# A change to a kernel

A Trainium2 kernel in raw Bass for eight cores. Each change is traced through the code before it is run; then its result is given, and at the end why.

## The inputs

From the reference program:

~~~python
kernel_name = 'mk_adj_resnorm_d1_adj_256_132656'
_drawn_inputs = setup_inputs
def setup_inputs(seed: int = 0):
    np.random.seed(seed)
    _w = jnp.asarray
    def _rec_inputs():
        import jax
        import jax.numpy as jnp
        _gk = jax.random.key(seed)
        x = -0.0005207 + 1.001 * jax.random.normal(jax.random.fold_in(_gk, 1), (8192, 256), jnp.float32)
        _w = (1.0 + jnp.arange(8192, dtype=jnp.float32)) ** -0.5
        _w = _w / _w.mean()
        _pij = jnp.clip(0.000488281 * _w[:, None] * _w[None, :], 0.0, 1.0)
        _a = jax.random.uniform(jax.random.fold_in(_gk, 2), (8192, 8192)) < _pij
        adj = _a.astype(jnp.int32)
        return x, adj
    x, adj = _rec_inputs()
    def _L0_gnn_setup():
        import jax, jax.numpy as jnp
        import numpy as np
        N, IN_DIM, OUT_DIM = (8192, 256, 256)
        NEG_INF = -1000000000.0
        key = jax.random.key(seed)
        k1, k2, k3, k4 = jax.random.split(key, 4)
        X = jax.random.normal(k1, (N, IN_DIM), dtype=jnp.float32)
        A = jax.random.randint(k2, (N, N), 0, 2).astype(jnp.int32)
        W_fc = jax.random.normal(k3, (IN_DIM, OUT_DIM), dtype=jnp.float32) * (1.0 / np.sqrt(IN_DIM))
        b_fc = jnp.zeros((OUT_DIM,), dtype=jnp.float32)
        w_att = jax.random.normal(k4, (2 * OUT_DIM,), dtype=jnp.float32) * (1.0 / np.sqrt(2 * OUT_DIM))
        b_att = jnp.zeros((), dtype=jnp.float32)
        return {'X': X, 'A': A, 'W_fc': W_fc, 'b_fc': b_fc, 'w_att': w_att, 'b_att': b_att}
    _L0_gnn_all = _L0_gnn_setup()
    _L0_gnn_in = {k: v for k, v in _L0_gnn_all.items() if k in ('W_fc', 'b_fc', 'w_att', 'b_att', )}
    del _L0_gnn_all
    return {
        "x": x,
        "adj": adj,
        "L0_gnn_W_fc": _L0_gnn_in["W_fc"],
        "L0_gnn_b_fc": _L0_gnn_in["b_fc"],
        "L0_gnn_w_att": _L0_gnn_in["w_att"],
        "L0_gnn_b_att": _L0_gnn_in["b_att"],
    }
def setup_inputs(seed=0):
    import zlib
    import numpy as np
    out = dict(_drawn_inputs(seed))
    spreads = {'L0_gnn_b_fc': (0.0, 0.1)}
    factors = {}
    for name, (base, spread) in spreads.items():
        noise = np.random.default_rng([zlib.crc32(name.encode()), seed]).standard_normal(out[name].shape)
        drawn = base * np.exp(spread * noise) if base else spread * noise
        out[name] = jnp.asarray(drawn.astype(out[name].dtype))
    for name, factor in factors.items():
        out[name] = (out[name] * factor).astype(out[name].dtype)
    return out
~~~

## The kernel

This version passes the check below. Parts that the changes do not touch are left out, as marked.

~~~python
from contextlib import ExitStack
from math import e as EULER, log
import numpy as np
import concourse.bass as bass
from concourse import mybir
F32 = mybir.dt.float32
F16 = mybir.dt.float16
BF16 = mybir.dt.bfloat16
I32 = mybir.dt.int32
ALU = mybir.AluOpType
ACT = mybir.ActivationFunctionType
AX = mybir.AxisListType
CORES = 8
P = 128
N = 8192
D = 256
KD = D // P
ATT = 2 * KD
WT_COLS = tuple(ATT + k * (D + 1) for k in range(KD + 1))
E1 = D + 1
GS = E1 + 1
ROWS = N // CORES
HALVES = 2
IT = ROWS // HALVES // P
RT = HALVES * IT
HW = IT * P
JT = 4
NB = N // P // JT
NT = NB * JT
CW = JT * HW
XW = JT * D
SIDE = 384
SEG_BLOCKS = (1, 1, 2, 3, 3, 3, 3)
SEGS = len(SEG_BLOCKS)
SEG_START = tuple(sum(SEG_BLOCKS[:s]) for s in range(SEGS + 1))
LAST_BLOCKS = 3
TRANSPOSE_STEP, PROJECT_STEP = 1, 3
RAW, MSK, GR = 5, 6, 4
CHUNKS = [(b, h) for b in range(NB - LAST_BLOCKS) for h in range(HALVES)]
CHUNKS += [(b, h) for h in range(HALVES) for b in range(NB - LAST_BLOCKS, NB)]
NCH = len(CHUNKS)
AT = {c: n for n, c in enumerate(CHUNKS)}
OPENED = {AT[(b, 0)]: b for b in range(NB)}
PARTS = 2
WARM_UP, WARM_ON = 23, 24
SOURCE_SLOT, BIAS_SLOT, SUM_SLOT, GUARD_SLOT, FOLD_SLOT = 6, 14, 9, 25, 26
ROW_LOADS_AFTER = 10
CONSTANTS = 12
EPS = 1e-5
NEG_INF = -1.0e9
SCALE = 2.0 ** 10
TINY = 2.0 ** -60
RANGE_MAX, SCORE_MAX, W_MAX, VAR_MAX = 8.0, 1024.0, 2.0, 1.0e30
G_MAX, G_MIN, G_SRC, G_W, G_CONST, G_RANGE, G_ROWS = range(7)
GUARDS = G_ROWS + RT
def segment_of(b):
    return max(s for s in range(SEGS) if SEG_START[s] <= b)
def score_slot(q):
    s = segment_of(q)
    first, slots = AT[(SEG_START[s - 1], 0)], 2 * SEG_BLOCKS[s - 1]
    return first + min(q - SEG_START[s], max(0, slots - 3))
def top_slot(s):
    return score_slot(SEG_START[s + 1] - 1)
SPREAD_AT = (None, 1, 3, 6, 11, 17, 24)
SPREAD_BANK = (0, 0, 1, 4, 2, 3, 5)
SPREADS = {n: s for s, n in enumerate(SPREAD_AT) if s}
TOTAL_BANKS = (6, 7)
SCORED_IN = {n: [q for q in range(1, NB) if score_slot(q) == n] for n in range(NCH)}
TOP_STARTS = {top_slot(s): s for s in range(1, SEGS)}
def build(nc, x_nodes, adjT, WT, W, b_fc, b_att, out):
    with ExitStack() as ctx:
        def sb(name, shape, dt=F32):
            return ctx.enter_context(nc.sbuf_tensor(name, shape, dt))
        def sem(name):
            return ctx.enter_context(nc.semaphore(name))
        x_all = sb("x_all", [P, NT, D])
        G = sb("G", [P, GR * JT, 2, GS], F16)
        raw = sb("raw", [P, RAW, CW], I32)
        mask = sb("mask", [P, MSK, CW], F16)
        xb = sb("xb", [P, RT, D])
        y = sb("y", [P, RT, D])
        Zf = sb("Zf", [P, IT, E1 + 3])
        ZT = sb("ZT", [P, 2, D])
        Wsb = sb("Wsb", [P, KD, D])
        att_WT = sb("att_WT", [P, ATT + KD * (D + 1)])
        wcol = sb("wcol", [P, 2 * KD, P])
        wd = sb("wd", [P, D + 1])
        ws = sb("ws", [P, D + 1])
        bx = sb("bx", [P, D])
        batt = sb("batt", [P, 1])
        ones = sb("ones", [P, P])
        ident = sb("ident", [P, P])
        diag = sb("diag", [P, P])
        junk_dve = sb("junk_dve", [P, 2, D], BF16)
        junk_src = sb("junk_src", [P, 2, D], BF16)
        xsum = sb("xsum", [P, JT, D])
        prior = sb("prior", [P, E1])
        s_dst = sb("s_dst", [P, NT])
# ... lines 99 to 107 left out
        guard = sb("guard", [P, G_ROWS])
# ... lines 109 to 112 left out
        flag = sb("flag", [P, 1], I32)
# ... lines 114 to 121 left out
        warm16 = sb("warm16", [P, P], F16)
        step_bias = sb("step_bias", [P, 1])
        banks = ctx.enter_context(nc.psum_tensor("banks", [P, 8, 512], F32))
        wt_in = [sem("wt_in0"), sem("wt_in1")]
        w_in, b_in = sem("w_in"), sem("b_in")
        raw0_in = [sem("raw0_in0"), sem("raw0_in1")]
        x_in = [sem(f"x_in{b}") for b in range(NB)]
        raw_in = [sem(f"raw_in{s}") for s in range(RAW)]
# ... lines 130 to 132 left out
        top_part_set, diag_set, top_mm, top_set = sem("top_part_set"), sem("diag_set"), sem("top_mm"), sem("top_set")
# ... lines 134 to 136 left out
        mask0_set, mask_set = sem("mask0_set"), sem("mask_set")
        mm_done, tile_done = sem("mm_done"), sem("tile_done")
        rescaled = [sem("rescaled0"), sem("rescaled1")]
        xsum_set, fold_set, prior_mm, prior_set = sem("xsum_set"), sem("fold_set"), sem("prior_mm"), sem("prior_set")
        xb_set, guard_set, checked = sem("xb_set"), sem("guard_set"), sem("checked")
# ... lines 142 to 149 left out
        fast, slow = Finish("fast"), Finish("slow")
# ... lines 151 to 154 left out
        def mask_made(n, part=PARTS - 1):
            return mask_set, (n - 1) * PARTS + part + 1
        def raw_there(n):
            return raw_in[n % RAW], 16 * (n // RAW + (n % RAW > 0))
        def mask_part(part):
            return slice(part * CW // PARTS, (part + 1) * CW // PARTS)
        def bank(r):
            return banks[:, r, :]
        def side(r):
            return banks[:, r, SIDE:SIDE + P]
        def g_slot(b):
            return G[:, b % GR * JT:(b % GR + 1) * JT, :, :]
        def block_done(b):
            return AT[(b, 1)] + 1
# ... lines 169 to 175 left out
        def transpose_sums(pe, f, r):
            pe.wait_ge(f.zf_set, r + 1)
            for k in range(KD):
                last = nc.tensor.transpose(bank(r)[:, k * P:(k + 1) * P], Zf[:, r % IT, k * P:(k + 1) * P], ident[:, :])
            last.then_inc(f.zt_mm, 1)
        def transposed(act, f, r):
            act.wait_ge(f.zt_mm, r + 1)
            if r >= 2:
                act.wait_ge(f.y_mm, r - 1)
            nc.scalar.activation(ZT[:, r % 2, :], bank(r)[:, 0:D], ACT.Copy).then_inc(f.zt_set, 1)
        def y_bank(r):
            return bank(r)[:, D:2 * D]
        def project(pe, f, r):
            pe.wait_ge(f.zt_set, r + 1)
            for k in range(KD):
                last = nc.tensor.matmul(y_bank(r), ZT[:, r % 2, k * P:(k + 1) * P], Wsb[:, k, :], start=(k == 0), stop=(k == KD - 1))
            last.then_inc(f.y_mm, 1)
        def reciprocal(dve, f, r):
            dve.wait_ge(f.zf_set, r + 1)
            nc.vector.reciprocal(rden[:, r:r + 1], Zf[:, r % IT, D:E1]).then_inc(f.rden_set, 1)
# ... lines 196 to 200 left out
        def moments(dve, f, r):
            dve.wait_ge(f.y_set, r + 1)
            nc.vector.bn_stats(stats[:, r, :], y[:, r, :]).then_inc(f.stats_set, 1)
        def deviation(dve, f, r):
            dve.wait_ge(f.stats_set, r + 1)
            nc.vector.bn_aggr(mv[:, r, :], stats[:, r, :]).then_inc(f.mv_set, 1)
        def end_of(dve, f, r):
            residual(dve, f, r)
            moments(dve, f, r)
            deviation(dve, f, r)
# ... lines 211 to 215 left out
        def on_act(r):
            return IT <= r < RT - 1
        def mean_shift(pool, f, r):
            pool.wait_ge(f.rstd_set, r + 1)
            nc.gpsimd.tensor_scalar(shift_out[:, r:r + 1], mv[:, r, 0:1], rstd[:, r:r + 1], -1.0, ALU.mult, ALU.mult)\
              .then_inc(f.shift_set, 1)
        def normalise_act(act, f, r):
            act.wait_ge(f.shift_set, r - IT + 1)
            nc.scalar.activation(y[:, r, :], y[:, r, :], ACT.Identity, bias=shift_out[:, r:r + 1],
                                 scale=rstd[:, r:r + 1]).then_inc(f.out_act, 1)
        def normalise_dve(dve, f, r):
            dve.wait_ge(f.rstd_set, r + 1)
            nc.vector.tensor_scalar(y[:, r, :], y[:, r, :], mv[:, r, 0:1], rstd[:, r:r + 1],
                                    ALU.subtract, ALU.mult).then_inc(f.out_dve, 1)
        def store(sp, f, r0, r1, done):
            on_dve = sum(not on_act(r) for r in range(r1))
            if any(not on_act(r) for r in range(r0, r1)):
                sp.wait_ge(f.out_dve, on_dve)
            if r1 > on_dve and any(on_act(r) for r in range(r0, r1)):
                sp.wait_ge(f.out_act, r1 - on_dve)
            sp.dma_start(out[:, r0 * D:r1 * D], y[:, r0:r1, :].rearrange("p r d -> p (r d)")).then_inc(done, 16)
        block = ctx.enter_context(nc.Block())
        @block.sync
        def _(sp):
            def load_nodes(q):
                sp.dma_start(x_all[:, q * JT:(q + 1) * JT, :], x_nodes[q].rearrange("p (t d) -> p t d", t=JT))\
                  .then_inc(x_in[q], 16)
            for k, (c0, c1) in enumerate(((0, WT_COLS[1]), (WT_COLS[1], WT_COLS[2]))):
                sp.dma_start(att_WT[:, c0:c1], WT[:, c0:c1]).then_inc(wt_in[k], 16)
            load_nodes(0)
            for n, (b, h) in enumerate(CHUNKS):
                if n:
                    for q in SCORED_IN[n]:
                        load_nodes(q)
                if n == RAW:
                    sp.wait_ge(mask0_set, JT)
                elif n > RAW:
                    sp.wait_ge(*mask_made(n - RAW))
                if n == 0:
                    for part in range(2):
                        at = slice(part * CW // 2, (part + 1) * CW // 2)
                        sp.dma_start(raw[:, 0, at], adjT[b, h, :, at]).then_inc(raw0_in[part], 16)
                    for q in SCORED_IN[0]:
                        load_nodes(q)
                else:
                    sp.dma_start(raw[:, n % RAW, :], adjT[b, h]).then_inc(raw_in[n % RAW], 16)
                if n == ROW_LOADS_AFTER:
                    sp.dma_start(Wsb[:, :, :], W.rearrange("p (k d) -> p k d", k=KD)).then_inc(w_in, 16)
                    sp.dma_start(bx[:, :], b_fc.to_broadcast([P, D])).then_inc(b_in, 16)
                    sp.dma_start(batt[:, :], b_att.to_broadcast([P, 1])).then_inc(b_in, 16)
            store(sp, fast, 0, IT, stored)
            store(sp, fast, IT, RT - 2, stored)
            store(sp, fast, RT - 2, RT - 1, stored)
            store(sp, fast, RT - 1, RT, stored)
            sp.wait_ge(flag_set, 1)
            again = sp.value_load(flag[0:1, 0:1], min_val=0, max_val=1)
            sp.wait_ge(stored, 16 * 4)
            with sp.If(again == 0):
                for h in range(HALVES):
                    for step in range(2 * NB):
                        n = 2 * NB * h + step
                        if n >= 2:
                            sp.wait_ge(gen_raw_used, n - 1)
                        sp.dma_start(raw[:, n % 2, :], adjT[step % NB, h]).then_inc(gen_raw_in[n % 2], 16)
                store(sp, slow, 0, RT, gen_stored)
                sp.wait_ge(gen_stored, 16)
        @block.gpsimd
        def _(pool):
            nc.gpsimd.memset(ones[:, :], 1.0).then_inc(const_set, 1)
            nc.gpsimd.memset(ident[:, :], 0.0).then_inc(const_set, 1)
            pool.wait_ge(const_set, 2)
            nc.gpsimd.affine_select(out=ident[:, :], in_=ident[:, :], compare_op=ALU.not_equal, fill=1.0,
                                    base=0, pattern=[[-1, P]], channel_multiplier=1).then_inc(ident_set, 1)
            nc.gpsimd.memset(step_bias[:, :], -100.0).then_inc(const_set, 1)
            nc.gpsimd.memset(euler[:, :], EULER).then_inc(const_set, 1)
            nc.gpsimd.memset(mhalf[:, :], -0.5).then_inc(const_set, 1)
            nc.gpsimd.memset(prior[:, D:E1], N * TINY).then_inc(const_set, 1)
            for column, bound in ((G_MAX, SCORE_MAX), (G_MIN, SCORE_MAX), (G_SRC, SCORE_MAX),
                                  (G_W, W_MAX), (G_CONST, SCORE_MAX), (G_RANGE, RANGE_MAX)):
                nc.gpsimd.memset(limit[:, column:column + 1], bound).then_inc(const_set, 1)
            pool.wait_ge(const_set, CONSTANTS)
            for s in range(1, SEGS):
                pool.wait_ge(drop_set, s)
                nc.gpsimd.tensor_tensor(rescale[:, s:s + 1], euler[:, 0:1], top_drop[:, s:s + 1], ALU.pow)\
                  .then_inc(rescale_set, 1)
                pool.wait_ge(above_set, s)
                for b in range(SEG_START[s], SEG_START[s + 1]):
                    of_block = slice(b * JT, (b + 1) * JT)
                    nc.gpsimd.tensor_tensor(e[:, of_block], euler[:, :], above[:, of_block], ALU.pow).then_inc(e_set, 1)
            for r in range(RT):
                inverse_deviation(pool, fast, r)
                if on_act(r):
                    mean_shift(pool, fast, r)
            pool.wait_ge(flag_set, 1)
            with pool.If(pool.value_load(flag[0:1, 0:1], min_val=0, max_val=1) == 0):
                for h in range(HALVES):
                    pool.wait_ge(gen_top_set, h + 1)
                    nc.gpsimd.partition_all_reduce(gen_peak, gen_top, P, bass.bass_isa.ReduceOp.max).then_inc(gen_max, 1)
                    for r in range(h * IT, (h + 1) * IT):
                        inverse_deviation(pool, slow, r)
                        if on_act(r):
                            mean_shift(pool, slow, r)
        @block.scalar
        def _(act):
            def exponentials():
                act.wait_ge(shift_set, 1)
                nc.scalar.activation(e[:, 0:JT], s_dst[:, 0:JT], ACT.Exp, bias=shift[:, 0:1]).then_inc(e_set, 1)
            def high(b):
                act.wait_ge(x_in[b], 16)
                act.wait_ge(e_set, b + 1)
                if b >= GR:
                    act.wait_ge(mm_done, block_done(b - GR))
                for t in range(JT):
                    j = b * JT + t
                    nc.scalar.activation(g_slot(b)[:, t, 0, 0:D], x_all[:, j, :], ACT.Copy, scale=e[:, j:j + 1])\
                      .then_inc(hi_set, 1)
            def rescale_high(s):
                act.wait_ge(rescale_set, s)
                act.wait_ge(mm_done, block_done(SEG_START[s] - 1))
                for r in range(IT, RT):
                    nc.scalar.activation(bank(r)[:, 0:E1], bank(r)[:, 0:E1], ACT.Copy, scale=rescale[:, s:s + 1])\
                      .then_inc(rescaled[1], 1)
            def to_mask(n):
                act.wait_ge(*raw_there(n))
                if n >= MSK:
                    act.wait_ge(mm_done, n - MSK + 1)
                for part in range(PARTS):
                    at = mask_part(part)
                    nc.scalar.activation(mask[:, n % MSK, at], raw[:, n % RAW, at], ACT.Sigmoid, bias=step_bias[:, 0:1],
                                         scale=200.0).then_inc(mask_set, 1)
            act.wait_ge(const_set, CONSTANTS)
            nc.scalar.activation(warm[:, :], step_bias[:, :], ACT.Exp)
            exponentials()
            high(0)
            for n, (b, h) in enumerate(CHUNKS):
                if n:
                    to_mask(n)
                if n in OPENED and b and b in SEG_START:
                    rescale_high(segment_of(b))
                if n + 1 in OPENED:
                    high(OPENED[n + 1])
                if n == NCH - 2:
                    for r in range(2):
                        transposed(act, fast, r)
            for r in range(2, RT):
                transposed(act, fast, r)
                if on_act(r - 2):
                    normalise_act(act, fast, r - 2)
            normalise_act(act, fast, RT - 2)
            act.wait_ge(flag_set, 1)
            with act.If(act.value_load(flag[0:1, 0:1], min_val=0, max_val=1) == 0):
                for n in range(HALVES * NB):
                    act.wait_ge(gen_diff, n + 1)
                    if n:
                        act.wait_ge(gen_mm, n)
                    nc.scalar.activation(gen_probs, gen_diffs, ACT.Exp).then_inc(gen_p, 1)
                    if n % NB == NB - 1:
                        rows = range(n // NB * IT, (n // NB + 1) * IT)
                        for r in rows:
                            transposed(act, slow, r)
                        for r in rows:
                            if on_act(r):
                                normalise_act(act, slow, r)
        @block.vector
        def _(dve):
            def scores(q):
                dve.wait_ge(x_in[q], 16)
                if q:
                    dve.wait_ge(wvec_set, 1)
                    vector = wd[:, 0:D]
                else:
                    dve.wait_ge(wvec_mm, 1)
                    vector = bank(6)[:, 0:D]
                for t in range(q * JT, (q + 1) * JT):
                    if t >= 2:
                        dve.wait_ge(score_set, t - 1)
                    nc.vector.tensor_tensor_reduce(out=junk_dve[:, t % 2, :], in0=x_all[:, t, :], in1=vector, scale=1.0,
                                                   scalar=0.0, op0=ALU.mult, op1=ALU.add,
                                                   accum_out=s_dst[:, t:t + 1]).then_inc(score_set, 1)
            def start_top(s):
                dve.wait_ge(score_set, SEG_START[s + 1] * JT)
                nc.vector.tensor_reduce(top_part[:, s:s + 1], s_dst[:, 0:SEG_START[s + 1] * JT], AX.X, ALU.max).then_inc(top_part_set, 1)
                dve.wait_ge(top_part_set, s + 1)
                if s:
                    dve.wait_ge(top_mm, s)
                else:
                    dve.wait_ge(ident_set, 1)
                nc.vector.tensor_scalar(diag[:, :], ident[:, :], top_part[:, s:s + 1], None, ALU.mult).then_inc(diag_set, 1)
            def finish_top(s):
                dve.wait_ge(top_mm, s + 1)
                nc.vector.tensor_reduce(top[:, s:s + 1], side(SPREAD_BANK[s]), AX.X, ALU.max).then_inc(top_set, 1)
                dve.wait_ge(top_set, s + 1)
                if s == 0:
                    nc.vector.tensor_scalar(shift[:, 0:1], top[:, 0:1], -1.0, log(SCALE), ALU.mult, ALU.add).then_inc(shift_set, 1)
                    return
                tiles = slice(SEG_START[s] * JT, SEG_START[s + 1] * JT)
                nc.vector.tensor_tensor(top_drop[:, s:s + 1], top[:, s - 1:s], top[:, s:s + 1], ALU.subtract).then_inc(drop_set, 1)
                nc.vector.tensor_scalar(above[:, tiles], s_dst[:, tiles], top[:, s:s + 1], log(SCALE), ALU.subtract, ALU.add)\
                  .then_inc(above_set, 1)
# ... lines 415 to 433 left out
            def source_score(r):
                if r == 0:
                    dve.wait_ge(wvec_set, 2)
                if r >= 2:
                    dve.wait_ge(src_set, r - 1)
                nc.vector.tensor_tensor_reduce(out=junk_src[:, r % 2, :], in0=x_all[:, r, :], in1=ws[:, 0:D], scale=1.0,
                                               scalar=0.0, op0=ALU.mult, op1=ALU.add,
                                               accum_out=s_src[:, r:r + 1]).then_inc(src_set, 1)
            def add_block(q):
                if q == 1:
                    first = x_all[:, 0:JT, :]
                else:
                    dve.wait_ge(xsum_set, q - 1)
                    first = xsum[:, :, :]
                nc.vector.tensor_tensor(xsum[:, :, :], first, x_all[:, q * JT:(q + 1) * JT, :], ALU.add).then_inc(xsum_set, 1)
            def fold():
                dve.wait_ge(xsum_set, NB - 1)
                nc.vector.tensor_tensor(xsum[:, 0:2, :], xsum[:, 0:2, :], xsum[:, 2:4, :], ALU.add).then_inc(xsum_set, 1)
                dve.wait_ge(xsum_set, NB)
                nc.vector.tensor_tensor(xsum[:, 0, :], xsum[:, 0, :], xsum[:, 1, :], ALU.add).then_inc(fold_set, 1)
            def keep_prior():
                dve.wait_ge(prior_mm, 1)
                for k, r in enumerate(TOTAL_BANKS):
                    nc.vector.tensor_scalar(prior[:, k * P:(k + 1) * P], side(r), TINY, None, ALU.mult).then_inc(prior_set, 1)
            def guard_parts():
                dve.wait_ge(top_set, SEGS)
                nc.vector.tensor_copy(guard[:, G_MAX:G_MAX + 1], top[:, SEGS - 1:SEGS]).then_inc(guard_set, 1)
                nc.vector.tensor_reduce(guard[:, G_MIN:G_MIN + 1], s_dst[:, :], AX.X, ALU.min, negate=True).then_inc(guard_set, 1)
                dve.wait_ge(src_set, RT)
                nc.vector.tensor_reduce(guard[:, G_SRC:G_SRC + 1], s_src[:, :], AX.X, ALU.max,
                                        apply_absolute_value=True).then_inc(guard_set, 1)
                dve.wait_ge(w_in, 16)
                nc.vector.tensor_reduce(guard[:, G_W:G_W + 1], Wsb[:, :, :].rearrange("p k d -> p (k d)"), AX.X,
                                        ALU.max, apply_absolute_value=True).then_inc(guard_set, 1)
                for c, value in enumerate((wd[:, D:D + 1], ws[:, D:D + 1], batt[:, :])):
                    nc.vector.tensor_copy(wtop[:, c:c + 1], value).then_inc(checked, 1)
                dve.wait_ge(checked, 3)
                nc.vector.tensor_reduce(guard[:, G_CONST:G_CONST + 1], wtop[:, 0:3], AX.X, ALU.max,
                                        apply_absolute_value=True).then_inc(guard_set, 1)
                dve.wait_ge(guard_set, 5)
                nc.vector.tensor_tensor(guard[:, G_RANGE:G_RANGE + 1], guard[:, G_MAX:G_MAX + 1], guard[:, G_MIN:G_MIN + 1],
                                        ALU.add).then_inc(guard_set, 1)
                dve.wait_ge(guard_set, 6)
                nc.vector.tensor_tensor(within[:, 0:G_ROWS], guard[:, 0:G_ROWS], limit[:, 0:G_ROWS], ALU.is_le).then_inc(checked, 1)
            def rows_held():
                dve.wait_ge(fast.mv_set, RT)
                nc.vector.tensor_scalar(within[:, G_ROWS:GUARDS], mv[:, :, 1], VAR_MAX, None, ALU.is_le).then_inc(checked, 1)
                dve.wait_ge(checked, 5)
                nc.vector.tensor_reduce(held[:, :], within[:, :], AX.X, ALU.min).then_inc(held_set, 1)
            def raise_flag():
                dve.wait_ge(held_mm, 1)
                nc.vector.tensor_scalar(flag[:, :], bank(0)[:, 0:1], P - 0.5, None, ALU.is_ge).then_inc(flag_set, 1)
            def sums(r):
                dve.wait_ge(tile_done, r + 1)
                if r >= IT:
                    dve.wait_ge(fast.zt_mm, r - IT + 1)
                    dve.wait_ge(fast.rden_set, r - IT + 1)
                nc.vector.tensor_tensor(Zf[:, r % IT, 0:E1], prior[:, :], bank(r)[:, 0:E1], ALU.add).then_inc(fast.zf_set, 1)
            nc.vector.memset(warm16[:, :], 0.0).then_inc(warm_set, 1)
            dve.wait_ge(const_set, 1)
            dve.wait_ge(wt_in[0], 16)
            for c in range(ATT):
                nc.vector.tensor_scalar(wcol[:, c, :], ones[:, :], att_WT[:, c:c + 1], None, ALU.mult).then_inc(wcol_set, 1)
            scores(0)
            start_top(0)
            for t in range(JT):
                if t == 1:
                    finish_top(0)
                dve.wait_ge(raw0_in[t // 2], 16)
                at = slice(t * HW, (t + 1) * HW)
                nc.vector.tensor_scalar(mask[:, 0, at], raw[:, 0, at], 0, None, ALU.is_gt).then_inc(mask0_set, 1)
            low(0)
            nc.vector.tensor_copy(wd[:, :], bank(6)[:, 0:D + 1]).then_inc(wvec_set, 1)
            dve.wait_ge(wvec_mm, 2)
            nc.vector.tensor_copy(ws[:, :], bank(7)[:, 0:D + 1]).then_inc(wvec_set, 1)
            for n, (b, h) in enumerate(CHUNKS):
                if n in SPREADS:
# ... lines 511 to 520 left out
                if 0 <= n - SOURCE_SLOT < RT:
                    source_score(n - SOURCE_SLOT)
                if n == BIAS_SLOT:
                    dve.wait_ge(b_in, 32)
                if 0 <= n - BIAS_SLOT < RT:
                    r = n - BIAS_SLOT
                    nc.vector.tensor_tensor(xb[:, r, :], x_all[:, r, :], bx[:, :], ALU.add).then_inc(xb_set, 1)
                if 1 <= n - SUM_SLOT < NB:
                    add_block(n - SUM_SLOT)
                if n == GUARD_SLOT:
                    guard_parts()
                if n == FOLD_SLOT:
                    fold()
                if n == FOLD_SLOT + 1:
                    keep_prior()
            dve.wait_ge(prior_set, 2)
            dve.wait_ge(const_set, CONSTANTS)
            for r in range(IT):
                sums(r)
                reciprocal(dve, fast, r)
            dve.wait_ge(xb_set, RT)
            for r in range(IT):
                end_of(dve, fast, r)
# ... lines 544 to 555 left out
            normalise_dve(dve, fast, RT - 1)
            raise_flag()
            dve.wait_ge(flag_set, 1)
            with dve.If(dve.value_load(flag[0:1, 0:1], min_val=0, max_val=1) == 0):
                done = [0]
                def step(instruction):
                    done[0] += 1
                    instruction.then_inc(gen_step, 1)
                    dve.wait_ge(gen_step, done[0])
                def tile(ap, t):
                    return ap[:, t * HW:(t + 1) * HW]
                step(nc.vector.tensor_scalar(s_src[:, :], s_src[:, :], ws[:, D:D + 1], None, ALU.add))
                step(nc.vector.tensor_scalar(s_dst[:, :], s_dst[:, :], wd[:, D:D + 1], None, ALU.add))
                for h in range(HALVES):
# ... lines 570 to 578 left out
                    for s in range(2 * NB):
# ... lines 580 to 582 left out
                        dve.sem_inc(gen_raw_used, 1)
                        for t in range(JT):
                            step(nc.vector.tensor_scalar(tile(gen_score, t), gen_src[:, 0:HW],
                                                         s_dst[:, b * JT + t:b * JT + t + 1], batt[:, 0:1], ALU.add, ALU.add))
                        step(nc.vector.tensor_tensor(gen_score, gen_score, gen_on, ALU.mult))
                        step(nc.vector.tensor_scalar(gen_on, gen_on, 1.0, -NEG_INF, ALU.subtract, ALU.mult))
                        if s > NB:
# ... lines 590 to 604 left out
                    for r in range(h * IT, (h + 1) * IT):
                        step(nc.vector.tensor_copy(Zf[:, r % IT, 0:D], bank(r % IT)[:, 0:D]))
                        nc.vector.tensor_copy(Zf[:, r % IT, D:E1], bank(IT + r % IT)[:, 0:1]).then_inc(slow.zf_set, 1)
                        reciprocal(dve, slow, r)
                    for r in range(h * IT, (h + 1) * IT):
                        end_of(dve, slow, r)
                        if not on_act(r):
                            normalise_dve(dve, slow, r)
        @block.tensor
        def _(pe):
            def warm_up(count):
                for _ in range(count):
                    nc.tensor.matmul(bank(5)[:, 0:P], warm16[:, :], warm16[:, :], start=True, stop=True)
            def broadcast_top(s):
                pe.wait_ge(diag_set, s + 1)
                nc.tensor.matmul(side(SPREAD_BANK[s]), ones[:, :], diag[:, :], start=(s == 0), stop=True, skip_group_check=True).then_inc(top_mm, 1)
            def total_nodes():
                pe.wait_ge(fold_set, 1)
                for k, r in enumerate(TOTAL_BANKS):
                    last = nc.tensor.matmul(side(r), ones[:, :], xsum[:, 0, k * P:(k + 1) * P], start=False, stop=True, skip_group_check=True)
                last.then_inc(prior_mm, 1)
            def product(n, t, i, part):
                b, h = CHUNKS[n]
                at = t * HW + i * P
                return nc.tensor.matmul(bank(h * IT + i)[:, 0:E1], mask[:, n % MSK, at:at + P], g_slot(b)[:, t, part, 0:E1],
                                        start=(b == 0 and t == 0 and part == 0),
                                        stop=(b + 1 in SEG_START and t == JT - 1 and part == 1), skip_group_check=True)
            def first_products():
                for t in range(JT):
                    pe.wait_ge(mask0_set, t + 1)
                    for part, (column_set, part_set) in enumerate(((den_hi_set, hi_set), (den_set, g_set))):
                        pe.wait_ge(column_set, 1)
                        pe.wait_ge(part_set, t + 1)
                        for i in range(IT):
                            last = product(0, t, i, part)
                last.then_inc(mm_done, 1)
            def products(n):
                b, h = CHUNKS[n]
                s = segment_of(b)
                opens, last_block = b == SEG_START[s], b == NB - 1
                if n == 1:
                    pe.wait_ge(wvec_set, 2)
                if n - 1 in SPREADS:
                    pe.wait_ge(top_set, SPREADS[n - 1] + 1)
                if n == AT[(NB - LAST_BLOCKS, HALVES - 1)]:
                    pe.wait_ge(prior_set, 2)
                if h == 0:
                    pe.wait_ge(den_set, b + 1)
                pairs = [(t, i) for t in range(JT) for i in range(IT)]
                if last_block:
                    half = JT // 2
                    pairs = [(t, i) for t in range(half) for i in range(IT)] + [(t, i) for i in range(IT) for t in range(half, JT)]
                for t, i in pairs:
                    if h == 0 and (i == 0 or last_block):
                        pe.wait_ge(g_set, b * JT + t + 1)
                    if i == 0 and t % (JT // PARTS) == 0:
                        pe.wait_ge(*mask_made(n, t * PARTS // JT))
                    if opens and s and t == 0:
                        pe.wait_ge(rescaled[h], IT * (s - 1) + i + 1)
                    for part in range(2):
                        last = product(n, t, i, part)
                    if last_block and t == JT - 1:
                        last.then_inc(tile_done, 1)
                        if h == HALVES - 1:
                            between_tiles(i)
                    if n >= NCH - LAST_BLOCKS and i == IT - 1 and not last_block:
                        between_chunks(JT * (n - (NCH - LAST_BLOCKS)) + t)
                if not last_block:
                    last.then_inc(mm_done, 1)
            def between_chunks(step):
                if step == 0:
                    pe.wait_ge(w_in, 16)
                if 0 <= step - PROJECT_STEP < IT:
                    project(pe, fast, step - PROJECT_STEP)
                if 0 <= step - TRANSPOSE_STEP < IT:
                    transpose_sums(pe, fast, step - TRANSPOSE_STEP)
# ... lines 681 to 687 left out
            for k in range(2 * KD):
                pe.wait_ge(wcol_set, k + 1)
                pe.wait_ge(wt_in[k % KD], 16)
                last = nc.tensor.matmul(bank(6 + k // KD)[:, 0:D + 1], wcol[:, k, :],
                                        att_WT[:, WT_COLS[k % KD]:WT_COLS[k % KD + 1]], start=(k % KD == 0), stop=(k % KD == KD - 1))
                if k % KD == KD - 1:
                    last.then_inc(wvec_mm, 1)
            warm_up(WARM_ON)
            broadcast_top(0)
            pe.wait_ge(top_set, 1)
            first_products()
            for n in range(1, NCH):
                if n in SPREADS:
                    broadcast_top(SPREADS[n])
                if n == FOLD_SLOT + 1:
                    total_nodes()
                products(n)
            transpose_sums(pe, fast, RT - 1)
            for r in range(RT - 2, RT):
                project(pe, fast, r)
            pe.wait_ge(held_set, 1)
            nc.tensor.matmul(bank(0)[:, 0:1], ones[:, :], held[:, :], start=True, stop=True).then_inc(held_mm, 1)
            pe.wait_ge(flag_set, 1)
            with pe.If(pe.value_load(flag[0:1, 0:1], min_val=0, max_val=1) == 0):
                for h in range(HALVES):
                    pe.wait_ge(gen_diag_set, h + 1)
                    if h:
                        pe.wait_ge(slow.y_set, IT)
                    nc.tensor.matmul(bank(7), ones[:, :], gen_diag, start=True, stop=True).then_inc(gen_src_mm, 1)
                    for b in range(NB):
                        n = NB * h + b
                        pe.wait_ge(gen_p, n + 1)
                        for t in range(JT):
                            for i in range(IT):
# ... lines 722 to 725 left out
                                last = nc.tensor.matmul(bank(IT + i)[:, 0:1], lhs, ones[:, 0:1],
                                                        start=(b == 0 and t == 0), stop=(b == NB - 1 and t == JT - 1))
                        last.then_inc(gen_mm, 1)
                    for r in range(h * IT, (h + 1) * IT):
                        transpose_sums(pe, slow, r)
# ... lines 731 to 733 left out
def kernel(**inputs):
# ... lines 735 to 738 left out
    W = np.ascontiguousarray(inputs["L0_gnn_W_fc"])
    b_fc = np.asarray(inputs["L0_gnn_b_fc"])
    w_att = np.asarray(inputs["L0_gnn_w_att"])
    WT = np.concatenate([W.T.reshape(KD, P, D), b_fc.reshape(KD, P, 1)], axis=2)
    att = w_att.reshape(2, KD, P)[::-1].reshape(ATT, P).T
    shared = {
        "WT": np.ascontiguousarray(np.concatenate([att, WT.transpose(1, 0, 2).reshape(P, KD * (D + 1))], axis=1)),
        "W": np.ascontiguousarray(W.reshape(KD, P, D).transpose(1, 0, 2)).reshape(P, KD * D),
        "b_fc": b_fc.reshape(1, D),
        "b_att": np.asarray(inputs["L0_gnn_b_att"]).reshape(1, 1),
    }
    per_core = []
    for c in range(CORES):
# ... lines 752 to 757 left out
        }
        per_core.append({**shared, **own})
    nc = bacc.Bacc("TRN2", target_bir_lowering=False, num_devices=1)
    names = ["x_nodes", "adjT", "WT", "W", "b_fc", "b_att"]
    args = [nc.dram_tensor(f"in_{k}", per_core[0][k].shape, mybir.dt.from_np(per_core[0][k].dtype),
                           kind="ExternalInput").ap() for k in names]
    out = nc.dram_tensor("out", (P, RT * D), F32, kind="ExternalOutput").ap()
# ... lines 765 to 769 left out
~~~

## The check

Each version is built for the chip and then run in the instruction-level simulator with its race detector on. The run must end, and the outputs must be finite and agree with the reference within bounds. A version can fail by a data race, a semaphore race, a deadlock, NaN or inf, wrong values, a read of memory that it has not written, or a refusal by the build. The simulator fills memory that was never written with NaN and refuses most reads of bytes that still belong to an earlier tile.

## Change 1, to the kernel above

~~~diff
--- before.py
+++ after.py
@@ -1,4 +1,4 @@
-from contextlib import ExitStack
+from contextlib import ExitStack, contextmanager
 from math import e as EULER, log
 import numpy as np
 import concourse.bass as bass
@@ -42,9 +42,9 @@
 AT = {c: n for n, c in enumerate(CHUNKS)}
 OPENED = {AT[(b, 0)]: b for b in range(NB)}
 PARTS = 2
-WARM_UP, WARM_ON = 23, 24
-SOURCE_SLOT, BIAS_SLOT, SUM_SLOT, GUARD_SLOT, FOLD_SLOT = 6, 14, 9, 25, 26
-ROW_LOADS_AFTER = 10
+WARM_UP, WARM_ON, WARM_LAST = 23, 24, 24
+SOURCE_SLOT, BIAS_SLOT, SUM_SLOT, FOLD_SLOT, GUARD_SLOT = 6, 19, 9, 25, 27
+ROW_LOADS_AFTER = 15
 CONSTANTS = 12
 EPS = 1e-5
 NEG_INF = -1.0e9
@@ -58,16 +58,16 @@
 def score_slot(q):
     s = segment_of(q)
     first, slots = AT[(SEG_START[s - 1], 0)], 2 * SEG_BLOCKS[s - 1]
-    return first + min(q - SEG_START[s], max(0, slots - 3))
+    return first + max(0, slots - 3 - (SEG_START[s + 1] - 1 - q))
 def top_slot(s):
     return score_slot(SEG_START[s + 1] - 1)
-SPREAD_AT = (None, 1, 3, 6, 11, 17, 24)
-SPREAD_BANK = (0, 0, 1, 4, 2, 3, 5)
+SPREAD_AT = (None, 1, 3, 6, 12, 18, 24)
+SPREAD_BANK = (0, 0, 1, 4, 5, 6, 7)
 SPREADS = {n: s for s, n in enumerate(SPREAD_AT) if s}
-TOTAL_BANKS = (6, 7)
+TOTAL_PIECES = ((6, 0, SIDE - E1), (7, SIDE - E1, 2 * (SIDE - E1)), (5, 2 * (SIDE - E1), D))
 SCORED_IN = {n: [q for q in range(1, NB) if score_slot(q) == n] for n in range(NCH)}
 TOP_STARTS = {top_slot(s): s for s in range(1, SEGS)}
-def build(nc, x_nodes, adjT, WT, W, b_fc, b_att, out):
+def build(nc, x_nodes, adjT, WT, W_b, out):
     with ExitStack() as ctx:
         def sb(name, shape, dt=F32):
             return ctx.enter_context(nc.sbuf_tensor(name, shape, dt))
@@ -81,13 +81,11 @@
         y = sb("y", [P, RT, D])
         Zf = sb("Zf", [P, IT, E1 + 3])
         ZT = sb("ZT", [P, 2, D])
-        Wsb = sb("Wsb", [P, KD, D])
+        row_consts = sb("row_consts", [P, KD * D + D + 1])
         att_WT = sb("att_WT", [P, ATT + KD * (D + 1)])
         wcol = sb("wcol", [P, 2 * KD, P])
         wd = sb("wd", [P, D + 1])
         ws = sb("ws", [P, D + 1])
-        bx = sb("bx", [P, D])
-        batt = sb("batt", [P, 1])
         ones = sb("ones", [P, P])
         ident = sb("ident", [P, P])
         diag = sb("diag", [P, P])
@@ -122,8 +120,10 @@
         warm16 = sb("warm16", [P, P], F16)
         step_bias = sb("step_bias", [P, 1])
         banks = ctx.enter_context(nc.psum_tensor("banks", [P, 8, 512], F32))
+        Wsb = row_consts[:, 0:KD * D].rearrange("p (k d) -> p k d", k=KD)
+        bx, batt = row_consts[:, KD * D:KD * D + D], row_consts[:, KD * D + D:KD * D + D + 1]
         wt_in = [sem("wt_in0"), sem("wt_in1")]
-        w_in, b_in = sem("w_in"), sem("b_in")
+        consts_in = sem("consts_in")
         raw0_in = [sem("raw0_in0"), sem("raw0_in1")]
         x_in = [sem(f"x_in{b}") for b in range(NB)]
         raw_in = [sem(f"raw_in{s}") for s in range(RAW)]
@@ -235,14 +235,21 @@
                 sp.wait_ge(f.out_act, r1 - on_dve)
             sp.dma_start(out[:, r0 * D:r1 * D], y[:, r0:r1, :].rearrange("p r d -> p (r d)")).then_inc(done, 16)
         block = ctx.enter_context(nc.Block())
+        @contextmanager
+        def general_path(engine, ahead, name):
+            again = engine.value_load(flag[0:1, 0:1], min_val=0, max_val=1)
+            engine.br_cond(again == 0, name, block.end_bb).branch_hint(ahead)
+            with nc.body(name, valid_engines=[engine.engine]):
+                yield
+                engine.br(block.end_bb)
         @block.sync
         def _(sp):
+            ahead = sp.mark_branch_hint_location()
             def load_nodes(q):
                 sp.dma_start(x_all[:, q * JT:(q + 1) * JT, :], x_nodes[q].rearrange("p (t d) -> p t d", t=JT))\
                   .then_inc(x_in[q], 16)
             for k, (c0, c1) in enumerate(((0, WT_COLS[1]), (WT_COLS[1], WT_COLS[2]))):
                 sp.dma_start(att_WT[:, c0:c1], WT[:, c0:c1]).then_inc(wt_in[k], 16)
-            load_nodes(0)
             for n, (b, h) in enumerate(CHUNKS):
                 if n:
                     for q in SCORED_IN[n]:
@@ -260,17 +267,14 @@
                 else:
                     sp.dma_start(raw[:, n % RAW, :], adjT[b, h]).then_inc(raw_in[n % RAW], 16)
                 if n == ROW_LOADS_AFTER:
-                    sp.dma_start(Wsb[:, :, :], W.rearrange("p (k d) -> p k d", k=KD)).then_inc(w_in, 16)
-                    sp.dma_start(bx[:, :], b_fc.to_broadcast([P, D])).then_inc(b_in, 16)
-                    sp.dma_start(batt[:, :], b_att.to_broadcast([P, 1])).then_inc(b_in, 16)
+                    sp.dma_start(row_consts[:, :], W_b).then_inc(consts_in, 16)
             store(sp, fast, 0, IT, stored)
             store(sp, fast, IT, RT - 2, stored)
             store(sp, fast, RT - 2, RT - 1, stored)
             store(sp, fast, RT - 1, RT, stored)
             sp.wait_ge(flag_set, 1)
-            again = sp.value_load(flag[0:1, 0:1], min_val=0, max_val=1)
             sp.wait_ge(stored, 16 * 4)
-            with sp.If(again == 0):
+            with general_path(sp, ahead, "general_sp"):
                 for h in range(HALVES):
                     for step in range(2 * NB):
                         n = 2 * NB * h + step
@@ -281,6 +285,7 @@
                 sp.wait_ge(gen_stored, 16)
         @block.gpsimd
         def _(pool):
+            ahead = pool.mark_branch_hint_location()
             nc.gpsimd.memset(ones[:, :], 1.0).then_inc(const_set, 1)
             nc.gpsimd.memset(ident[:, :], 0.0).then_inc(const_set, 1)
             pool.wait_ge(const_set, 2)
@@ -307,7 +312,7 @@
                 if on_act(r):
                     mean_shift(pool, fast, r)
             pool.wait_ge(flag_set, 1)
-            with pool.If(pool.value_load(flag[0:1, 0:1], min_val=0, max_val=1) == 0):
+            with general_path(pool, ahead, "general_pool"):
                 for h in range(HALVES):
                     pool.wait_ge(gen_top_set, h + 1)
                     nc.gpsimd.partition_all_reduce(gen_peak, gen_top, P, bass.bass_isa.ReduceOp.max).then_inc(gen_max, 1)
@@ -317,6 +322,7 @@
                             mean_shift(pool, slow, r)
         @block.scalar
         def _(act):
+            ahead = act.mark_branch_hint_location()
             def exponentials():
                 act.wait_ge(shift_set, 1)
                 nc.scalar.activation(e[:, 0:JT], s_dst[:, 0:JT], ACT.Exp, bias=shift[:, 0:1]).then_inc(e_set, 1)
@@ -343,6 +349,7 @@
                     at = mask_part(part)
                     nc.scalar.activation(mask[:, n % MSK, at], raw[:, n % RAW, at], ACT.Sigmoid, bias=step_bias[:, 0:1],
                                          scale=200.0).then_inc(mask_set, 1)
+            act.dma_start(x_all[:, 0:JT, :], x_nodes[0].rearrange("p (t d) -> p t d", t=JT)).then_inc(x_in[0], 16)
             act.wait_ge(const_set, CONSTANTS)
             nc.scalar.activation(warm[:, :], step_bias[:, :], ACT.Exp)
             exponentials()
@@ -359,11 +366,10 @@
                         transposed(act, fast, r)
             for r in range(2, RT):
                 transposed(act, fast, r)
-                if on_act(r - 2):
-                    normalise_act(act, fast, r - 2)
-            normalise_act(act, fast, RT - 2)
+            for r in range(IT, RT - 1):
+                normalise_act(act, fast, r)
             act.wait_ge(flag_set, 1)
-            with act.If(act.value_load(flag[0:1, 0:1], min_val=0, max_val=1) == 0):
+            with general_path(act, ahead, "general_act"):
                 for n in range(HALVES * NB):
                     act.wait_ge(gen_diff, n + 1)
                     if n:
@@ -378,6 +384,7 @@
                                 normalise_act(act, slow, r)
         @block.vector
         def _(dve):
+            ahead = dve.mark_branch_hint_location()
             def scores(q):
                 dve.wait_ge(x_in[q], 16)
                 if q:
@@ -453,8 +460,8 @@
                 nc.vector.tensor_tensor(xsum[:, 0, :], xsum[:, 0, :], xsum[:, 1, :], ALU.add).then_inc(fold_set, 1)
             def keep_prior():
                 dve.wait_ge(prior_mm, 1)
-                for k, r in enumerate(TOTAL_BANKS):
-                    nc.vector.tensor_scalar(prior[:, k * P:(k + 1) * P], side(r), TINY, None, ALU.mult).then_inc(prior_set, 1)
+                for r, c0, c1 in TOTAL_PIECES:
+                    nc.vector.tensor_scalar(prior[:, c0:c1], bank(r)[:, E1:E1 + c1 - c0], TINY, None, ALU.mult).then_inc(prior_set, 1)
             def guard_parts():
                 dve.wait_ge(top_set, SEGS)
                 nc.vector.tensor_copy(guard[:, G_MAX:G_MAX + 1], top[:, SEGS - 1:SEGS]).then_inc(guard_set, 1)
@@ -462,10 +469,10 @@
                 dve.wait_ge(src_set, RT)
                 nc.vector.tensor_reduce(guard[:, G_SRC:G_SRC + 1], s_src[:, :], AX.X, ALU.max,
                                         apply_absolute_value=True).then_inc(guard_set, 1)
-                dve.wait_ge(w_in, 16)
-                nc.vector.tensor_reduce(guard[:, G_W:G_W + 1], Wsb[:, :, :].rearrange("p k d -> p (k d)"), AX.X,
+                dve.wait_ge(consts_in, 16)
+                nc.vector.tensor_reduce(guard[:, G_W:G_W + 1], row_consts[:, 0:KD * D], AX.X,
                                         ALU.max, apply_absolute_value=True).then_inc(guard_set, 1)
-                for c, value in enumerate((wd[:, D:D + 1], ws[:, D:D + 1], batt[:, :])):
+                for c, value in enumerate((wd[:, D:D + 1], ws[:, D:D + 1], batt)):
                     nc.vector.tensor_copy(wtop[:, c:c + 1], value).then_inc(checked, 1)
                 dve.wait_ge(checked, 3)
                 nc.vector.tensor_reduce(guard[:, G_CONST:G_CONST + 1], wtop[:, 0:3], AX.X, ALU.max,
@@ -496,9 +503,8 @@
                 nc.vector.tensor_scalar(wcol[:, c, :], ones[:, :], att_WT[:, c:c + 1], None, ALU.mult).then_inc(wcol_set, 1)
             scores(0)
             start_top(0)
+            finish_top(0)
             for t in range(JT):
-                if t == 1:
-                    finish_top(0)
                 dve.wait_ge(raw0_in[t // 2], 16)
                 at = slice(t * HW, (t + 1) * HW)
                 nc.vector.tensor_scalar(mask[:, 0, at], raw[:, 0, at], 0, None, ALU.is_gt).then_inc(mask0_set, 1)
@@ -521,19 +527,19 @@
                 if 0 <= n - SOURCE_SLOT < RT:
                     source_score(n - SOURCE_SLOT)
                 if n == BIAS_SLOT:
-                    dve.wait_ge(b_in, 32)
+                    dve.wait_ge(consts_in, 16)
                 if 0 <= n - BIAS_SLOT < RT:
                     r = n - BIAS_SLOT
-                    nc.vector.tensor_tensor(xb[:, r, :], x_all[:, r, :], bx[:, :], ALU.add).then_inc(xb_set, 1)
+                    nc.vector.tensor_tensor(xb[:, r, :], x_all[:, r, :], bx, ALU.add).then_inc(xb_set, 1)
                 if 1 <= n - SUM_SLOT < NB:
                     add_block(n - SUM_SLOT)
                 if n == GUARD_SLOT:
                     guard_parts()
                 if n == FOLD_SLOT:
                     fold()
-                if n == FOLD_SLOT + 1:
+                if n == FOLD_SLOT + 2:
                     keep_prior()
-            dve.wait_ge(prior_set, 2)
+            dve.wait_ge(prior_set, len(TOTAL_PIECES))
             dve.wait_ge(const_set, CONSTANTS)
             for r in range(IT):
                 sums(r)
@@ -556,7 +562,7 @@
             normalise_dve(dve, fast, RT - 1)
             raise_flag()
             dve.wait_ge(flag_set, 1)
-            with dve.If(dve.value_load(flag[0:1, 0:1], min_val=0, max_val=1) == 0):
+            with general_path(dve, ahead, "general_dve"):
                 done = [0]
                 def step(instruction):
                     done[0] += 1
@@ -583,7 +589,7 @@
                         dve.sem_inc(gen_raw_used, 1)
                         for t in range(JT):
                             step(nc.vector.tensor_scalar(tile(gen_score, t), gen_src[:, 0:HW],
-                                                         s_dst[:, b * JT + t:b * JT + t + 1], batt[:, 0:1], ALU.add, ALU.add))
+                                                         s_dst[:, b * JT + t:b * JT + t + 1], batt, ALU.add, ALU.add))
                         step(nc.vector.tensor_tensor(gen_score, gen_score, gen_on, ALU.mult))
                         step(nc.vector.tensor_scalar(gen_on, gen_on, 1.0, -NEG_INF, ALU.subtract, ALU.mult))
                         if s > NB:
@@ -612,6 +618,7 @@
                             normalise_dve(dve, slow, r)
         @block.tensor
         def _(pe):
+            ahead = pe.mark_branch_hint_location()
             def warm_up(count):
                 for _ in range(count):
                     nc.tensor.matmul(bank(5)[:, 0:P], warm16[:, :], warm16[:, :], start=True, stop=True)
@@ -620,8 +627,9 @@
                 nc.tensor.matmul(side(SPREAD_BANK[s]), ones[:, :], diag[:, :], start=(s == 0), stop=True, skip_group_check=True).then_inc(top_mm, 1)
             def total_nodes():
                 pe.wait_ge(fold_set, 1)
-                for k, r in enumerate(TOTAL_BANKS):
-                    last = nc.tensor.matmul(side(r), ones[:, :], xsum[:, 0, k * P:(k + 1) * P], start=False, stop=True, skip_group_check=True)
+                pe.wait_ge(rescaled[1], IT * (SEGS - 1))
+                for r, c0, c1 in TOTAL_PIECES:
+                    last = nc.tensor.matmul(bank(r)[:, E1:E1 + c1 - c0], ones[:, :], xsum[:, 0, c0:c1], start=False, stop=True, skip_group_check=True)
                 last.then_inc(prior_mm, 1)
             def product(n, t, i, part):
                 b, h = CHUNKS[n]
@@ -647,7 +655,7 @@
                 if n - 1 in SPREADS:
                     pe.wait_ge(top_set, SPREADS[n - 1] + 1)
                 if n == AT[(NB - LAST_BLOCKS, HALVES - 1)]:
-                    pe.wait_ge(prior_set, 2)
+                    pe.wait_ge(prior_set, len(TOTAL_PIECES))
                 if h == 0:
                     pe.wait_ge(den_set, b + 1)
                 pairs = [(t, i) for t in range(JT) for i in range(IT)]
@@ -673,7 +681,7 @@
                     last.then_inc(mm_done, 1)
             def between_chunks(step):
                 if step == 0:
-                    pe.wait_ge(w_in, 16)
+                    pe.wait_ge(consts_in, 16)
                 if 0 <= step - PROJECT_STEP < IT:
                     project(pe, fast, step - PROJECT_STEP)
                 if 0 <= step - TRANSPOSE_STEP < IT:
@@ -694,12 +702,13 @@
                     last.then_inc(wvec_mm, 1)
             warm_up(WARM_ON)
             broadcast_top(0)
+            warm_up(WARM_LAST)
             pe.wait_ge(top_set, 1)
             first_products()
             for n in range(1, NCH):
                 if n in SPREADS:
                     broadcast_top(SPREADS[n])
-                if n == FOLD_SLOT + 1:
+                if n == FOLD_SLOT + 2:
                     total_nodes()
                 products(n)
             transpose_sums(pe, fast, RT - 1)
@@ -708,7 +717,7 @@
             pe.wait_ge(held_set, 1)
             nc.tensor.matmul(bank(0)[:, 0:1], ones[:, :], held[:, :], start=True, stop=True).then_inc(held_mm, 1)
             pe.wait_ge(flag_set, 1)
-            with pe.If(pe.value_load(flag[0:1, 0:1], min_val=0, max_val=1) == 0):
+            with general_path(pe, ahead, "general_pe"):
                 for h in range(HALVES):
                     pe.wait_ge(gen_diag_set, h + 1)
                     if h:
@@ -743,9 +752,9 @@
     att = w_att.reshape(2, KD, P)[::-1].reshape(ATT, P).T
     shared = {
         "WT": np.ascontiguousarray(np.concatenate([att, WT.transpose(1, 0, 2).reshape(P, KD * (D + 1))], axis=1)),
-        "W": np.ascontiguousarray(W.reshape(KD, P, D).transpose(1, 0, 2)).reshape(P, KD * D),
-        "b_fc": b_fc.reshape(1, D),
-        "b_att": np.asarray(inputs["L0_gnn_b_att"]).reshape(1, 1),
+        "W_b": np.ascontiguousarray(np.concatenate(
+            [W.reshape(KD, P, D).transpose(1, 0, 2).reshape(P, KD * D), np.repeat(b_fc.reshape(1, D), P, axis=0),
+             np.repeat(np.asarray(inputs["L0_gnn_b_att"]).reshape(1, 1), P, axis=0)], axis=1)),
     }
     per_core = []
     for c in range(CORES):
@@ -758,7 +767,7 @@
         }
         per_core.append({**shared, **own})
     nc = bacc.Bacc("TRN2", target_bir_lowering=False, num_devices=1)
-    names = ["x_nodes", "adjT", "WT", "W", "b_fc", "b_att"]
+    names = ["x_nodes", "adjT", "WT", "W_b"]
     args = [nc.dram_tensor(f"in_{k}", per_core[0][k].shape, mybir.dt.from_np(per_core[0][k].dtype),
                            kind="ExternalInput").ap() for k in names]
     out = nc.dram_tensor("out", (P, RT * D), F32, kind="ExternalOutput").ap()
~~~

### Trace

1. Hunks in order.
 - `contextmanager` is imported.
 - Constants: `WARM_LAST` = 24, BIAS 14→19, FOLD 26→25, GUARD 25→27, `ROW_LOADS_AFTER` 10→15.
 - `score_slot` formula; `SPREAD_AT` 11→12 and 17→18; `SPREAD_BANK` for s=4,5,6 from 2,3,5 to 5,6,7; `TOTAL_PIECES` in banks 6, 7, 5.
 - `Wsb`, `bx`, `batt` become views of `row_consts`; `w_in` and `b_in` become `consts_in`.
 - Five `If` blocks become `general_path`.
 - Node block 0 is loaded from the scalar queue.
 - Scalar normalisation runs after all `transposed` calls.
 - `finish_top(0)` precedes the first mask loop.
 - `keep_prior` and `total_nodes` use the pieces, with a new wait on `rescaled[1]`; extra warm-up matmuls go to bank 5.
 - The host packs `W_b`.

2. Chunk numbers. ROWS=1024, IT=4, RT=8. `SEG_START` is 0,1,2,4,7,10,13,16. AT[(b,h)] = 2b+h up to 25; 26–28 are blocks 13–15 with h=0, and 29–31 are h=1. New score slots: q=1→0; 2,3→2; 4,5,6→4,4,5; 7,8,9→9,10,11; 10–12→15,16,17; 13–15→21,22,23. Top slots are 0,2,5,11,17,23, each one before its spread 1,3,6,12,18,24. Spread 12 is two slots before chunk 14, which opens block 7. Spreads 6 and 24 had the same distance of two to chunks 8 and 26 in the kernel above, so the partly unseen `low` meets no new distance.

3. Can the loads for the later score slots arrive? SP issues `SCORED_IN[n]` before the wait `mask_made(n - RAW)`. At n=23 it has passed mask 17, which needs `mm_done` 12. The vector engine's slot 23 is not needed for that. `add_block(15)` runs at n=24 and scores(15) at 23; `add_block(7)` runs at 16 against 9. Each sum reads a block whose `x_in` the same engine has already waited on.

4. Is a spread bank shared by two engines at once? s=4: `broadcast_top(4)` writes bank 5 columns 384–511 before products(12), which has h=0 and writes banks 0–3. Products(13) writes banks 4–7, but first `pe.wait_ge(top_set, SPREADS[n - 1] + 1)` asks for 5, so the vector read of bank 5 is over. At 18 (bank 6) and 24 (bank 7) the chunk also has h=0, with waits of 6 and 7 at chunks 19 and 25. The scalar engine touches banks 4–7 in `rescale_high(3)`; products(9) waits for that before PE reaches 12. `rescale_high(4)` waits for `rescale_set` 4, which comes through `drop_set` after `top_set`. Both sides are ordered.

5. Do the spreads, with `start=False`, meet clear bits? The Trainium skill's PSUM page says a first matmul clears a whole bank's bits in the quadrants it writes. Product(1,0,i,0) has `start` true on each of banks 4–7 with 128 output partitions. Later products write columns 0–256 only. Side columns of banks 5, 6 and 7 are first written by their spread, so it overwrites. The warm-up in bank 5 writes columns 0–127, before chunk 1.

6. Total pieces. SIDE−E1 = 384−257 = 127. Pieces: bank 6 columns 257–383 for 0–126; bank 7 columns 257–383 for 127–253; bank 5 columns 257–258 for 254–255. That covers 256 columns and stops short of side column 384. Those columns have had no write since the clear, so `start=False` overwrites. Operands are fp32 with widths 127, 127 and 2, each inside one bank.

7. Does PE meet `rescale_high(6)` in banks 5–7? `pe.wait_ge(rescaled[1], IT * (SEGS - 1))` is 24; six segments times four increments give 24. The scalar engine does it at its n=26, after `to_mask(26)`, waiting for `mm_done` 26 (chunk 25 finished) and `rescale_set` 6. PE reaches n=27 after issuing products(26), which needs mask 26, already ahead of `rescale_high(6)` on the scalar queue. No cycle: nothing in that rescale needs PE past chunk 25.

8. `keep_prior` stays at slot 27 (25+2, formerly 26+1), as does `total_nodes`. `fold` at 25 follows `add_block(15)` at 24 and waits for `xsum_set` 15. `guard_parts` at 27 waits for `top_set` 7, `src_set` 8 and `consts_in`. Three `prior_set` increments match both waits of `len(TOTAL_PIECES)`. Products 27 and 28 use banks 0–3; chunk 29, the first into banks 4–7, waits for all three reads. `rescale_low` is partly unseen, but the earlier schedule also reached slot 27 with this handshake.

9. Does the late constants load leave a read uncovered? One DMA at SP n=15 fills 769 columns (512+256+1), and `W_b` has 769 columns and 128 rows. Readers: bias at slot 19, `guard_parts`, and PE at `step == 0`, each waiting for `consts_in` 16. xb runs at 19–26, all eight rows, before `xb_set` RT. SP n=15 needs mask 10 only, so vector slot 19 cannot block it. `batt` is still a [P,1] operand, and `Wsb[:, k, :]` indexes a view as `g_slot(b)[...]` already does.

10. Block 0 load: SP's `load_nodes(0)` is gone and `SCORED_IN` starts at q=1, so the scalar DMA is the only increment of `x_in[0]`. It is issued before any wait. The DMA page allows plain copies from ACT.

11. `finish_top(0)` first: it needs `top_mm` 1, from `broadcast_top(0)`, which needs `diag_set` 1 from the preceding `start_top(0)`. PE has not yet waited for `mask0_set`. The added warm-up sits after the broadcast and writes bank 5 only; the vector engine reads banks 0 and 6 or 7 then. It closes there.

12. Scalar tail: `transposed(7)` needs `zt_mm` 8 and `y_mm` 6, neither of which comes from `out_act`. Normalise runs for 4, 5, 6 in the same order, each with its `shift_set` wait. `residual` and `between_tiles` are partly left out, yet the printed users of `out_act` are only the stores.

13. `general_path`: the flag is loaded after `flag_set` on every engine; SP also keeps its wait for `stored`. The branch enters the named body on zero and otherwise goes to `block.end_bb`; nothing printed follows the region on any engine. The five names are distinct. Whether `Block` accepts `br_cond` as the end of an engine's stream, and the hint calls, is builder behaviour that the lines do not show; no fault can be stated from it. With in-range inputs the flag is 1 and the body is skipped.

14. Weighing: no fault was found. The riskiest new access is PE writing bank 5–7 totals beside the scalar rescale, closed by the wait for 24; next are the vector reads there, closed by `prior_set` 3 before chunk 29. The remaining risk is the new branch construction. The forecast is a pass.

Verdict before the run: it passes the check (chance of passing: 87 in 100).

### Result

The version passed the check. It also gave the right result on a Trainium2 chip.

## Why change 1 passed

A near version failed with a data race:

~~~text
PsumBankConflict: PSUM bank conflict (core 0): DVE READ(banks) and the earlier PE WRITE(banks) both use PSUM bank 2, partitions 0-31, and nothing orders them: the earlier instruction is PE instruction #478 and engine DVE is only synchronized with PE instructions through #464.
Prior Instruction I-4014 :  PE Matmult out=[dt.float32@banks_set+1024:[[4096, 128], [1, 257]]] in=[dt.float16@G_set+4902:[[8256, 128], [1, 257]], dt.float16@mask_set+768:[[12288, 128], [1, 128]]] start_tensor_calc=False stop_tensor_calc=False tile_size=(128, 128) tile_position=(0, 0) 
[cut]
~~~

From that version to this one:

~~~diff
--- before.py
+++ after.py
@@ -63,7 +63,7 @@
     return score_slot(SEG_START[s + 1] - 1)
 SPREAD_AT = (None, 1, 3, 6, 12, 18, 24)
-SPREAD_BANK = (0, 0, 1, 4, 2, 3, 5)
+SPREAD_BANK = (0, 0, 1, 4, 5, 6, 7)
 SPREADS = {n: s for s, n in enumerate(SPREAD_AT) if s}
-TOTAL_BANKS = (6, 7)
+TOTAL_PIECES = ((6, 0, SIDE - E1), (7, SIDE - E1, 2 * (SIDE - E1)), (5, 2 * (SIDE - E1), D))
 SCORED_IN = {n: [q for q in range(1, NB) if score_slot(q) == n] for n in range(NCH)}
 TOP_STARTS = {top_slot(s): s for s in range(1, SEGS)}
@@ -461,6 +461,6 @@
             def keep_prior():
                 dve.wait_ge(prior_mm, 1)
-                for k, r in enumerate(TOTAL_BANKS):
-                    nc.vector.tensor_scalar(prior[:, k * P:(k + 1) * P], side(r), TINY, None, ALU.mult).then_inc(prior_set, 1)
+                for r, c0, c1 in TOTAL_PIECES:
+                    nc.vector.tensor_scalar(prior[:, c0:c1], bank(r)[:, E1:E1 + c1 - c0], TINY, None, ALU.mult).then_inc(prior_set, 1)
             def guard_parts():
                 dve.wait_ge(top_set, SEGS)
@@ -540,5 +540,5 @@
                 if n == FOLD_SLOT + 2:
                     keep_prior()
-            dve.wait_ge(prior_set, 2)
+            dve.wait_ge(prior_set, len(TOTAL_PIECES))
             dve.wait_ge(const_set, CONSTANTS)
             for r in range(IT):
@@ -628,6 +628,7 @@
             def total_nodes():
                 pe.wait_ge(fold_set, 1)
-                for k, r in enumerate(TOTAL_BANKS):
-                    last = nc.tensor.matmul(side(r), ones[:, :], xsum[:, 0, k * P:(k + 1) * P], start=False, stop=True, skip_group_check=True)
+                pe.wait_ge(rescaled[1], IT * (SEGS - 1))
+                for r, c0, c1 in TOTAL_PIECES:
+                    last = nc.tensor.matmul(bank(r)[:, E1:E1 + c1 - c0], ones[:, :], xsum[:, 0, c0:c1], start=False, stop=True, skip_group_check=True)
                 last.then_inc(prior_mm, 1)
             def product(n, t, i, part):
@@ -655,5 +656,5 @@
                     pe.wait_ge(top_set, SPREADS[n - 1] + 1)
                 if n == AT[(NB - LAST_BLOCKS, HALVES - 1)]:
-                    pe.wait_ge(prior_set, 2)
+                    pe.wait_ge(prior_set, len(TOTAL_PIECES))
                 if h == 0:
                     pe.wait_ge(den_set, b + 1)
~~~

The easiest break is the move of two spreads, `SPREAD_AT` 11→12 and 17→18. Chunks 11 and 17 have h=1 and fill banks 4–7; chunks 12 and 18 have h=0 and fill banks 0–3. The vector engine reads the spread in `finish_top` while those products run, and PE waits for `top_set` only in the next chunk, `if n - 1 in SPREADS`. So the bank must lie in the other half. `SPREAD_BANK = (0, 0, 1, 4, 5, 6, 7)` does that.

The near version kept banks 2 and 3. Its message fits chunk 12: mask offset 768 is slot 0, t=1, i=2; G offset 4902 is slot 2, t=1, part 1, so b=6; the output starts at 2·512=1024, bank 2. The read is `side(SPREAD_BANK[4])`: counted in matmuls, #478 is the fourteenth product of chunk 12 (eight at t=0, then two each for i=0, 1 and 2 at t=1), so #464, the last PE instruction that the vector engine is ordered after, is the `broadcast_top(4)` issued just before that chunk, and `finish_top(4)` waits for exactly that one. In the kernel before the change, bank 2 was safe because chunk 11 wrote banks 4–7 and chunk 12 waited. The rule is from the message and the PSUM page: two engines on one bank and quadrant need an order, whatever the columns.

The total pieces follow: sides 6 and 7 now hold spreads with bits set, so `start=False` there would add. The columns from E1 up to SIDE are still clear. The wait for 24 orders PE after the scalar rescale. Neither omission was run alone.

The trace in hindsight. The forecast was right. Step 4 decided it: spreads 12, 18 and 24 fall in h=0 chunks on banks 0–3 while the reads are in 5, 6 and 7, with waits of 5, 6 and 7 one chunk later. Steps 5 to 7 close the clear bits, the 127+127+2 columns and the 24 rescale increments. Steps 2, 8 and 12 lean partly on `low`, `rescale_low`, `residual` and `between_tiles`, which are left out. Step 13 left the named-body branch open; the build and run settle that it is accepted and that the fast path ends, while the general path stays not run as far as the result shows.

To carry over. When a PSUM read slot is moved by one chunk in a kernel whose chunks alternate bank halves, recompute which banks PE writes until its next wait, and check the read's bank against them by bank, not by column.
